# A change to a kernel

A Trainium2 kernel in raw Bass. Each change is traced through the code before it is run; then its result is given, and at the end why.

## The inputs

From the reference program:

~~~python
kernel_name = 'mk_prb_d1_jaxref_r8_654f49'
~~~

The reference program's inputs, by name, type and shape:

~~~text
L0_attn_x: float32 [2, 1024, 128]
L0_attn_Wq: float32 [128, 128]
L0_attn_Wk: float32 [128, 128]
L0_attn_Wv: float32 [128, 128]
L0_attn_Wo: float32 [128, 128]
L0_attn_lambda_q1: float32 [8]
L0_attn_lambda_k1: float32 [8]
L0_attn_lambda_q2: float32 [8]
L0_attn_lambda_k2: float32 [8]
L0_ffn_W1: float32 [128, 32]
L0_ffn_b1: float32 [32]
L0_ffn_W2: float32 [32, 8]
L0_ffn_b2: float32 [8]
L0_ffn_Wa: float32 [8, 128, 512]
L0_ffn_Wb: float32 [8, 512, 128]
~~~

## The kernel

This version passes the check below. Parts that the changes do not touch are left out, as marked.

~~~python
from contextlib import ExitStack
import math
import numpy as np
import concourse.bass as bass
from concourse import mybir
ALU = mybir.AluOpType
ACT = mybir.ActivationFunctionType
F32 = mybir.dt.float32
F32R = mybir.dt.float32r
I32 = mybir.dt.int32
AX = mybir.AxisListType
P = 128
BATCH, SEQ = 2, 1024
TOKENS = BATCH * SEQ
TILES = TOKENS // P
TB = SEQ // P
BANK = 512
CHUNKS = TOKENS // BANK
CB = SEQ // BANK
HEADS, SUBHEADS, DQ, DV = 8, 16, 8, 16
# ... lines 21 to 25 left out
QUAD = 32
GJ = P // QUAD
GB = SUBHEADS // GJ
GROUPS = BATCH * GB
PROD_ROWS = 3 * DQ
MAX_ROW = PROD_ROWS
ZONES, TOP_K, FF, ROUTER = 8, 3, 512, 32
FC = FF // P
PICKS = TOP_K * BATCH
UZ = CB * FC
UNITS = PICKS * UZ
H_LEAD = 3
H_BUFS = 4
# ... lines 39 to 46 left out
KQ_OWN, KQ_BUFS = 3, 5
LEAD_BANKS = 3
LEAD = UNITS * LEAD_BANKS // GJ
SLOTS = 2 * ALL_UNITS + 2 * GROUPS
MAX_STEPS = 116
# ... lines 52 to 58 stand in the diff
def half_slot(hx):
    return min(33 * hx + 44, SLOTS - 1)
def lead_slots(n):
    return [divmod(x, GJ) for x in range(n * LEAD_BANKS, (n + 1) * LEAD_BANKS)]
def lead_ring(t, k):
# ... lines 64 to 70 stand in the diff
        extra = (t % 8 == 2 and t > 2) + (t == QUADS - 1)
        for k in range(GJ + extra):
# ... lines 73 to 79 left out
def last_lead_slot(banks, steps=UNITS):
    t, k = lead_slots(steps - 1)[-1]
    return max(x for x in range(quad_slot(t) + k + 1) if SLOT_BANK[x] in banks)
# ... lines 83 to 86 left out
HEADS_AT = (MAX_STEPS + 4, MAX_STEPS + 5, ALL_STEPS - 3)
PLACE = (0, 2, 1, 3)
# ... lines 89 to 101 stand in the diff
        ps = ctx.enter_context(nc.psum_tensor("ps", [P, 8, BANK], F32))
        base = (nc.sbuf_base + 31) // 32 * 32
        ctx.enter_context(nc.sbuf_tensor("arena", [P, ARENA // 4], F32))
        def region(start, *parts):
            at, made = start, []
            for name, shape, dt in parts:
                made.append(nc.alloc_sbuf_tensor_at(name, shape, dt, offset=base + at))
# ... lines 109 to 115 stand in the diff
            ("V", [P, GROUPS * TB * 2 * QUAD], F32),
            ("xnH", [P, TOKENS], F32R), ("xnL", [P, TOKENS], F32R),
            ("Q", [P, KQ_OWN, SEQ], F32R), ("K", [P, KQ_OWN, SEQ], F32R),
            ("lam_in", [DQ, 4], F32), ("w1_in", [P, ROUTER], F32), ("b1_in", [ROUTER, 1], F32),
            ("w2_in", [ROUTER, ZONES], F32), ("b2_in", [1, ZONES], F32), ("eps", [P, 1], F32),
            ("stats", [P, TILES, 6], F32), ("mv", [P, TILES, 2], F32), ("rstd", [P, TILES], F32), ("shift", [P, TILES], F32),
# ... lines 122 to 128 stand in the diff
            ("tab", [P, 4, SEQ], F32),
            ("rope", [P, 2, BANK], F32))
# ... lines 131 to 138 stand in the diff
            ("wb_f", [P, 2, FF], F32), ("wbH", [P, 2, FF], F32R), ("wbL", [P, 2, FF], F32R),
            ("h", [P, HF_BUFS, BANK], F32), ("hH", [P, H_BUFS, BANK], F32R), ("hL", [P, H_BUFS, BANK], F32R),
# ... lines 141 to 145 left out
        assert r3b <= r3 and max(r4, r4b) <= ARENA, (ARENA, r1, r2, r3, r4, r4b)
        V = V1[:].rearrange("p (g t h d) -> p g t h d", g=GROUPS, t=TB, h=2)
# ... lines 148 to 153 stand in the diff
        k_scr = nc.dram_tensor("k_scr", (GROUPS, P, SEQ), F32, kind="Internal").ap()
        q_scr = nc.dram_tensor("q_scr", (GROUPS, P, SEQ), F32, kind="Internal").ap()
# ... lines 156 to 162 stand in the diff
            sem("scr_out"), sem("fill_out"), sem("qmax_in"), sem("out_done"))
        kq_in = [sem(f"kq_in{i}") for i in range(KQ_BUFS)]
        sp_waited, pool_waited = sem("sp_waited"), sem("pool_waited")
        fills, fills2 = sem("fills"), sem("fills2")
        zeros_done, warm, mv_done, sd_done, shift_done, xn_done, xa_done = sem("zeros_done"), sem("warm"), sem("mv_done"), sem("sd_done"), sem("shift_done"), sem("xn_done"), sem("xa_done")
        xt_done, xh_done, xl_done, id_done = sem("xt_done"), sem("xh_done"), sem("xl_done"), sem("id_done")
        wh_done, w_split = sem("wh_done"), sem("w_split")
        proj_done, rot_done, rope_done, ropeh_done, ropel_done = (
            sem("proj_done"), sem("rot_done"), sem("rope_done"), sem("ropeh_done"), sem("ropel_done"))
        v_done, v_out = sem("v_done"), sem("v_out")
        vt_ps, vt_done = sem("vt_ps"), sem("vt_done")
        pool_ps, pool_done, hid_ps, hid_sb, logit_ps, negl, expl, wsel, wb_ps, wbc_done = (
# ... lines 175 to 180 stand in the diff
        wbh_done, wb_split, h_done, hl_done = sem("wbh_done"), sem("wb_split"), sem("h_done"), sem("hl_done")
        g1_done, gelu_done, hs_free, z_out = sem("g1_done"), sem("gelu_done"), sem("hs_free"), sem("z_out")
        slot_made = [sem(f"made{j}") for j in range(GJ)]
        half_made, slot_read, neg_f_done, neg_high, neg_done = (
            sem("half_made"), sem("slot_read"), sem("neg_f_done"), sem("neg_high"), sem("neg_done"))
# ... lines 186 to 189 left out
        heads_ps, sq_done, ss_done, std_done, rcp_done, rms_done, an_done, ant_done, o_ps, o_done = (
            sem("heads_ps"), sem("sq_done"), sem("ss_done"), sem("std_done"), sem("rcp_done"), sem("rms_done"),
            sem("an_done"), sem("ant_done"), sem("o_ps"), sem("o_done"))
        block = ctx.enter_context(nc.Block())
        @block.sync
        def _(sp):
# ... lines 196 to 202 stand in the diff
                for half in range(2):
                    sp.dma_start(scr[half * GB:(half + 1) * GB].rearrange("g (j s r) t -> (g j) s r t", j=GJ, r=DQ)[:, 3],
                                 source).then_inc(fill_out, 16)
            sp.wait_ge(fills2, 1)
            fill_rows(k_scr, V1[:, 0:SEQ])
            sp.wait_ge(zeros_done, 1)
# ... lines 209 to 220 stand in the diff
            def raw_load(e, zone):
                sp.sem_inc(sp_waited, 1)
                sp.dma_start(wa_raw[:, e % 2, :], wa[zone]).then_inc(raw_in[e % 2], 16)
                sp.dma_start(wb_raw[:, e % 2, :], wb[zone]).then_inc(raw_in[e % 2], 16)
            def raw_next(e):
                sp.wait_ge(wa_split, e + 1)
                sp.sem_inc(sp_waited, 1)
                sp.wait_ge(wb_done, e + 1)
                raw_load(e + 2, zones[e + 2])
            def kq_load(i):
                sp.sem_inc(sp_waited, 1)
                sp.dma_start(Ks[i % KQ_BUFS].bitcast(F32), k_scr[i]).then_inc(kq_in[i % KQ_BUFS], 16)
                sp.dma_start(Qs[i % KQ_BUFS].bitcast(F32), q_scr[i]).then_inc(kq_in[i % KQ_BUFS], 16)
            def max_rows(hx):
                i, half = hx // 2, hx % 2
                sp.wait_ge(slot_read, half_slot(hx) + 1)
                for part, row in ((max_hl[0:16], MAX_ROW), (max_hl[16:32], MAX_ROW + 1)):
                    dst = Qs[i % KQ_BUFS][row:P:QUAD, half * BANK:(half + 1) * BANK].bitcast(F32)
# ... lines 239 to 267 stand in the diff
            sp.sem_inc(sp_waited, 1)
            for i in range(KQ_OWN, KQ_BUFS):
# ... lines 270 to 285 left out
        def _(pool):
            nc.gpsimd.memset(eps[:], EPS).then_inc(fills, 1)
            nc.gpsimd.memset(V1[:], 1.0).then_inc(fills2, 1)
            pool.wait_ge(wh_done, 1)
# ... lines 290 to 300 stand in the diff
            def rope_add(m):
                pool.wait_ge(rot_done, 2 * (m + 1))
                if m >= 2:
# ... lines 304 to 323 stand in the diff
            def wb_zone_low(e):
                par = e % 2
                pool.wait_ge(wbh_done, e + 1)
                nc.gpsimd.tensor_tensor(wbL[:, par, :], wb_f[:, par, :], wbH[:, par, :], ALU.subtract).then_inc(wb_split, 1)
# ... lines 328 to 336 left out
            def h_low(n):
                pool.wait_ge(gelu_done, n + 1)
                pool.sem_inc(pool_waited, 1)
                pool.wait_ge(hs_free, n + 1)
# ... lines 341 to 363 stand in the diff
                if n % UZ == 5 and e < PICKS:
                    wb_zone_low(e)
# ... lines 366 to 391 left out
                    shares_of_rows(s // TB - 1)
        @block.scalar
# ... lines 394 to 399 stand in the diff
            nc.scalar.activation(lt[:, 7:8], eps[:], ACT.Sqrt).then_inc(warm, 1)
            act.wait_ge(w_arr, 16)
            nc.scalar.activation(wH[:], w_in[:], ACT.Copy).then_inc(wh_done, 1)
            def root(b):
                act.wait_ge(mv_done, TB * (b + 1))
                nc.scalar.activation(rstd[:, b * TB:(b + 1) * TB], mv[:, b * TB:(b + 1) * TB, 1], ACT.Sqrt,
                                     bias=eps[:, 0:1]).then_inc(sd_done, 1)
            def normal(b):
                act.wait_ge(shift_done, b + 1)
                for n in range(b * TB + FC, (b + 1) * TB):
                    nc.scalar.activation(XN[:, n, :], X[:, n, :], ACT.Identity, scale=rstd[:, n:n + 1],
                                         bias=shift[:, n:n + 1]).then_inc(xa_done, 1)
            def xn_high(c):
# ... lines 413 to 471 stand in the diff
                    act.wait_ge(hl_done, n + 1 - HF_BUFS)
                nc.scalar.activation(h[:, n % HF_BUFS, :], ps[:, 6 + n % 2, :], ACT.Gelu_apprx_tanh).then_inc(h_done, 1)
                act.wait_ge(hs_free, n + 1)
                nc.scalar.activation(hH[:, n % H_BUFS, :], ps[:, 6 + n % 2, :], ACT.Gelu_apprx_tanh).then_inc(gelu_done, 1)
            def wb_zone_high(e):
                act.wait_ge(wb_done, e + 1)
                nc.scalar.activation(wbH[:, e % 2, :], wb_f[:, e % 2, :], ACT.Copy).then_inc(wbh_done, 1)
            def sums_copy(c):
                act.wait_ge(hs_free, H_BUFS + sum_steps(c))
                nc.scalar.activation(zT[:, c * BANK:(c + 1) * BANK], ps[:, c, :], ACT.Copy).then_inc(z_out, 1)
# ... lines 482 to 492 stand in the diff
            def exps(n, par):
                for jj in range(2):
# ... lines 495 to 504 left out
            def roots(c, end):
                act.wait_ge(ss_done, end)
                nc.scalar.activation(sd[:, c:end, :], ss[:, c:end, :], ACT.Sqrt, scale=1.0 / DV,
                                     bias=epsc[:, 0:1]).then_inc(std_done, 1)
# ... lines 509 to 528 left out
        def _(dve):
# ... lines 530 to 535 left out
            def statistics(b):
                dve.wait_ge(x_in[b], 16)
                for n in range(b * TB, (b + 1) * TB):
                    last = nc.vector.bn_stats(stats[:, n, :], X[:, n, :])
# ... lines 540 to 543 left out
            def normal(b):
                r, v, t = rstd[:, b * TB:(b + 1) * TB], lnt[:, 0, :], lnt[:, 1, :]
                dve.wait_ge(sd_done, b + 1)
                link(nc.vector.reciprocal(r, r))
                link(nc.vector.tensor_scalar(v, mv[:, b * TB:(b + 1) * TB, 1], EPS, -0.5, ALU.add, ALU.mult))
                link(nc.vector.tensor_tensor(t, r, r, ALU.mult))
                link(nc.vector.tensor_tensor(t, t, v, ALU.mult))
                link(nc.vector.scalar_tensor_tensor(r, t, 1.5, r, ALU.add, ALU.mult))
                nc.vector.scalar_tensor_tensor(shift[:, b * TB:(b + 1) * TB], mv[:, b * TB:(b + 1) * TB, 0], -1.0, r,
                                               ALU.mult, ALU.mult).then_inc(shift_done, 1)
                for n in range(b * TB, b * TB + FC):
                    nc.vector.tensor_scalar(XN[:, n, :], X[:, n, :], mv[:, n, 0:1], rstd[:, n:n + 1],
                                            ALU.subtract, ALU.mult).then_inc(xn_done, 1)
            def xn_low(c):
# ... lines 558 to 569 stand in the diff
                    nc.vector.tensor_tensor(rot[:, m % ROT_BUFS, r, :], ps[:, proj_bank(k), :],
                                            tab[:, 2 * kind + r, c * BANK:(c + 1) * BANK],
# ... lines 572 to 590 stand in the diff
                if e >= 2:
                    dve.wait_ge(hs_free, H_BUFS + UZ * (e - 1))
                w = wbc[:, e:e + 1]
                nc.vector.tensor_scalar(wb_f[:, par, :], wb_raw[:, par, :], w, None, ALU.mult).then_inc(wb_done, 1)
# ... lines 595 to 601 stand in the diff
            eq = rt[:, 128:192].rearrange("b (e j) -> b e j", j=ZONES)
            tri = cst[0:BATCH, C_TRI:C_TRI + 64].rearrange("b (e j) -> b e j", j=ZONES)
# ... lines 604 to 613 left out
            at = rt[:, 64:64 + TOP_K * ZONES].rearrange("b (r e) -> b r e", e=ZONES)
# ... lines 615 to 622 left out
            nc.vector.tensor_scalar(pick[:], rt[:, 35:35 + TOP_K], ZONES - 1.0, None, ALU.min).then_inc(pick_done, 1)
            link(nc.vector.tensor_tensor(both[:, 0], at, rt[:, 16:24].unsqueeze(1).broadcast_to([BATCH, TOP_K, ZONES]),
                                         ALU.mult))
            link(nc.vector.tensor_reduce(rt[:, 32:32 + TOP_K], both[:, 0], AX.X, ALU.add))
            link(nc.vector.tensor_reduce(rt[:, 3:4], rt[:, 32:32 + TOP_K], AX.X, ALU.add))
# ... lines 628 to 641 stand in the diff
                nc.vector.tensor_reduce(part_max[:, tile // FC % 2, j * FC + tile % FC, sh:sh + 1],
                                        ps[:, SLOT_BANK[quad_slot(t) + k], :], AX.X, ALU.max).then_inc(slot_read, 1)
# ... lines 644 to 659 left out
            def lambdas():
# ... lines 661 to 674 left out
                nc.vector.scalar_tensor_tensor(comb[:], cst[:, C_E1:C_E1 + 2 * QUAD], nlc, comb[:],
                                               ALU.mult, ALU.add).then_inc(comb_done, 1)
# ... lines 677 to 682 stand in the diff
                if part == 0:
                    dve.wait_ge(a_out, a + 1)
# ... lines 685 to 738 left out
        def _(pe):
            mm = nc.tensor.matmul
            def keep_warm(n):
                for _ in range(n):
                    mm(ps[:, 7, :], Q[:, 1, 0:P], Q[:, 1, 0:BANK], start=True, stop=True)
# ... lines 744 to 746 left out
            def turn(c):
                pe.wait_ge(xa_done if c % CB else xn_done, FC * (c // CB + 1))
                for k in range(FC):
                    last = nc.tensor.transpose(ps[:, c, k * P:(k + 1) * P], XN[:, c * FC + k, :], ident)
                last.then_inc(xt_done, 1)
            def pool_sums(b):
                for n in range(b * TB, (b + 1) * TB):
                    last = mm(ps[:, 7, 96 + b:97 + b], XN[:, n, :], cst[:, C_ONE:C_ONE + 1], start=n == b * TB,
                              stop=n == (b + 1) * TB - 1)
                last.then_inc(pool_ps, 1)
            def three(o, lh, ll, rh, rl, start, stop):
                mm(o, lh, rh, start=start, stop=False)
                mm(o, lh, rl, start=False, stop=False)
                return mm(o, ll, rh, start=False, stop=stop)
# ... lines 761 to 832 stand in the diff
                c, f, par = chunk(n), n % FC, n // UZ % 2
                t = slice(c * BANK, (c + 1) * BANK)
# ... lines 835 to 837 left out
            def second(n):
                f = n % FC
                end = n // UZ % TOP_K == TOP_K - 1 and f == FC - 1
                par, f = n // UZ % 2, slice(f * P, (f + 1) * P)
                mm(ps[:, chunk(n), :], wbH[:, par, f], hH[:, n % H_BUFS, :], start=False, stop=False, skip_group_check=True)
# ... lines 843 to 856 stand in the diff
                if SLOT_BEFORE[x] is not None:
                    pe.wait_ge(slot_read, SLOT_BEFORE[x] + 1)
                elif SLOT_BANK[x] < CB:
                    pe.wait_ge(z_out, SLOT_BANK[x] + 1)
            def half_transpose(hx):
# ... lines 862 to 865 left out
                ring_free(x)
                nc.tensor.transpose(ps[0:32, SLOT_BANK[x], 0:P], neg_max[:, hx % 2, :].bitcast(F32), ident).then_inc(half_made, 1)
# ... lines 868 to 875 stand in the diff
                if k == GJ - 1 and t % TB == 2 and t > 2:
                    half_transpose(t // TB - 1)
            def heads_sum(c):
# ... lines 879 to 882 left out
                for g in range(GB):
# ... lines 884 to 886 left out
                    last = mm(o[:, :, g // 2, :], comb[:], U[:, a * HALF_U:(a + 1) * HALF_U], start=True, stop=True)
# ... lines 888 to 893 left out
            def probs_v(s, par):
                st = s % TB
                for k in range(GJ):
                    j = PLACE[k]
                    last = mm(ps[QUAD * j:QUAD * (j + 1), B_PV, :], Vg[:, par, st, j // 2, :], E[:, s % 2, k, :],
# ... lines 899 to 907 stand in the diff
                    if a % UZ == 0:
                        pe.wait_ge(wa_split, a // UZ + 1)
# ... lines 910 to 918 stand in the diff
                second(n)
            pe.wait_ge(qmax_in, 32)
            pe.wait_ge(slot_read, last_lead_slot((0, 1)) + 1)
            pe.sem_inc(e_free, 2)
# ... lines 923 to 964 left out
            def product(c, count):
                pe.wait_ge(ant_done, count)
                for k in range(FC):
                    last = mm(ps[:, O_BANK[c], k * P:(k + 1) * P], AnT[:, (c * FC + k) * P:(c * FC + k + 1) * P],
# ... lines 969 to 982 left out
def shape_constants():
    c = np.zeros((P, C_END), np.float32)
    r = np.arange(P)
    c[:, C_ID:C_ID + P] = np.eye(P)
    for j in range(GJ):
        for i in range(QUAD):
            c[QUAD * j + i, (C_E0 if j % 2 == 0 else C_E1) + (j // 2) * QUAD + i] = 1
    for b in range(BATCH):
        c[b, C_SEL + b * P:C_SEL + (b + 1) * P] = 1
# ... lines 992 to 998 stand in the diff
    sv = (np.arange(0, DQ, 2, dtype=np.float32) + np.float32(0.4 * DQ)) / np.float32(1.4 * DQ)
    scale = sv[None, :].astype(np.float64) ** ((pos - SEQ // 2) / 512.0)[:, None]
    scale = np.concatenate([scale, scale], axis=-1)
    sign = np.where(np.arange(DQ) % 2 == 0, -1.0, 1.0)[None, :]
# ... lines 1003 to 1014 stand in the diff
        "x": g["L0_attn_x"].reshape(TOKENS, P),
# ... lines 1016 to 1021 left out
        "b2": g["L0_ffn_b2"].reshape(1, ZONES),
# ... lines 1023 to 1028 stand in the diff
    nc = bacc.Bacc("TRN2", target_bir_lowering=False, num_devices=1)
    args = [nc.dram_tensor(k, v.shape, mybir.dt.from_np(v.dtype), kind="ExternalInput").ap() for k, v in arrays.items()]
# ... lines 1031 to 1034 left out
~~~

## The check

Each version is built for the chip and then run in the instruction-level simulator with its race detector on. The run must end, and the outputs must be finite and agree with the reference within bounds. A version can fail by a data race, a semaphore race, a deadlock, NaN or inf, wrong values, a read of memory that it has not written, or a refusal by the build. The simulator fills memory that was never written with NaN and refuses most reads of bytes that still belong to an earlier tile.

## Change 1, to the kernel above

~~~diff
--- before.py
+++ after.py
@@ -52,7 +52,7 @@
 NB = BANK // QUAD
 HALF_U = NB * DV
 ARENA = 206 * 1024
-C_ID, C_E0, C_E1, C_SEL, C_TRI, C_PLACE, C_ZONE, C_ONE, C_END = 0, 128, 192, 256, 512, 576, 600, 624, 752
+C_ID, C_E0, C_E1, C_SEL, C_TRI, C_PLACE, C_ZONE, C_ONE, C_K1, C_END = 0, 128, 192, 256, 512, 576, 600, 624, 752, 753
 RING, B_PV = (4, 5, 7), 6
 def quad_slot(t):
     return 4 * t + max(0, (t - 3) // 8)
@@ -64,7 +64,7 @@
     if t >= LEAD:
         return RING
     n = (GJ * t + k) // LEAD_BANKS
-    return (4, 5, 2, 3) if n < 22 else (4, 5, 3, 0) if n < 26 else (4, 5, 0, 1)
+    return (4, 5, 2) if n < 22 else (4, 5, 0) if n < 26 else (4, 5, 0, 1)
 def ring_tables():
     banks, before, last = [], [], {}
     for t in range(QUADS):
@@ -89,13 +89,20 @@
 TAIL_ORDER = (0, 1, 3, 2)
 HEADS_BANK = RING + (0,)
 O_BANK = (1, 2, 3, B_PV)
+PROJ = ((0, 0), (1, 0), (1, 1), (0, 1), (0, 2), (0, 3), (1, 2), (1, 3))
+PROJ_BANK = ((4, 5), (6, 0), (1, 4), (5, 6))
+STRIP_BANK = (0, 0, 1, 1)
+X_BANK = 3
+V_BANK = (2, 3, X_BANK, X_BANK)
+BESIDE = {0: ("value", 2), 2: ("turn", 2), 4: ("value", 3), 6: ("turn", 3)}
+BESIDE.update({8 + 2 * k: ("project", 8 + k) for k in range(8)})
 def proj_bank(k):
-    return 4 + (k % 3 if k < 14 else k % 2)
+    return PROJ_BANK[k // 2][k % 2] if k < 8 else X_BANK
 def sum_steps(c):
     return UZ * TOP_K * (c // CB + 1) - FC * (CB - 1 - c % CB)
 def strip(j):
     return slice(QUAD * j, QUAD * (j + 1))
-def build(nc, x, wqkv, wo, lam, w1, b1, w2, b2, wa, wb, consts, tables, out):
+def build(nc, x, wqkv, wo, lam, w1, b1, w2, b2, wa, wb, consts, strips, tables, out):
     with ExitStack() as ctx:
         def sem(name):
             return ctx.enter_context(nc.semaphore(name))
@@ -109,7 +116,7 @@
                 at += (4 * math.prod(shape[1:]) + 31) // 32 * 32
             return made, at
         (X, cst, wo_in, identR, XN, V1, xnH, xnL, Q, K, lam_in, w1_in, b1_in, w2_in, b2_in, eps, stats, mv, rstd, shift,
-         ss, sd, pooled, hid, rt, wbc, pick, lam_p, lam_e, lt, epsc, limit, lnt, comb, part_max, neg_f, neg_max, max_hl), r1 = region(
+         ss, sd, pooled, hid, rt, wbc, pick, lam_p, lam_e, lt, epsc, limit, lnt, comb, sel, part_max, neg_f, neg_max, max_hl), r1 = region(
             0,
             ("X", [P, TILES, P], F32), ("cst", [P, C_END], F32), ("wo_in", [P, P], F32),
             ("identR", [P, P], F32R), ("XN", [P, TILES, P], F32),
@@ -122,7 +129,7 @@
             ("ss", [P, CHUNKS, QUAD], F32), ("sd", [P, CHUNKS, QUAD], F32), ("pooled", [P, BATCH], F32), ("hid", [ROUTER, BATCH], F32), ("rt", [BATCH, 256], F32),
             ("wbc", [P, PICKS], F32), ("pick", [BATCH, TOP_K], I32), ("lam_p", [DQ, 2], F32), ("lam_e", [P, 2], F32),
             ("lt", [P, 8], F32), ("epsc", [P, 1], F32), ("limit", [P, 1], F32), ("lnt", [P, 2, TB], F32), ("comb", [P, 2 * QUAD], F32),
-            ("part_max", [P, 2, 16, 2], F32), ("neg_f", [P, 2, 16], F32),
+            ("sel", [QUAD, 4, P], F32R), ("part_max", [P, 2, 16, 2], F32), ("neg_f", [P, 2, 16], F32),
             ("neg_max", [P, 2, 2 * 16], F32R), ("max_hl", [2 * 16, 2, P], F32R))
         (tab, rope), r2 = region(
             r1,
@@ -131,8 +138,7 @@
         (ropeH, ropeL, w_in, wH, wL), r3 = region(
             r2, ("ropeH", [P, 2, SEQ], F32R), ("ropeL", [P, 2, SEQ], F32R),
             ("w_in", [P, 5, P], F32), ("wH", [P, 5, P], F32R), ("wL", [P, 5, P], F32R))
-        (zT, Vg), r3b = region(
-            r2, ("zT", [P, TOKENS], F32), ("Vg", [P, 2, TB, 2, QUAD], F32))
+        (Vg,), r3b = region(r2, ("Vg", [P, 2, TB, 2, QUAD], F32))
         (wa_raw, wb_raw, waH, waL, wb_f, wbH, wbL, h, hH, hL, rot, vT), r4 = region(
             r3, ("wa_raw", [P, 2, FF], F32), ("wb_raw", [P, 2, FF], F32),
             ("waH", [P, 2, FF], F32R), ("waL", [P, 2, FF], F32R),
@@ -148,6 +154,7 @@
         ident = cst[:, C_ID:C_ID + P]
         ones = cst[:, C_ONE:C_ONE + P]
         RES = XN
+        zT = XN[:].rearrange("p n d -> p (n d)")
         Qs = [Q[:, i, :] for i in range(KQ_OWN)] + [xnH[:, 0:SEQ], xnL[:, 0:SEQ]]
         Ks = [K[:, i, :] for i in range(KQ_OWN)] + [xnH[:, SEQ:], xnL[:, SEQ:]]
         sq = [V1[:, k * BANK:(k + 1) * BANK] for k in range(2)]
@@ -156,7 +163,7 @@
         def products(th):
             return AT[:, th, :].rearrange("p (k c) -> p k c", c=QUAD)[:, :, 0:DV]
         x_in = [sem(f"x_in{b}") for b in range(BATCH)]
-        c_in, w_arr, s_in = sem("c_in"), sem("w_arr"), sem("s_in")
+        c_in, w_arr, s_in, sel_in = sem("c_in"), sem("w_arr"), sem("s_in"), sem("sel_in")
         tab_in = [sem("tab_q"), sem("tab_k")]
         raw_in = [sem(f"raw_in{i}") for i in range(2)]
         scr_out, fill_out, qmax_in, out_done = (
@@ -175,6 +182,8 @@
             sem("pool_ps"), sem("pool_done"), sem("hid_ps"), sem("hid_sb"), sem("logit_ps"),
             sem("negl"), sem("expl"), sem("wsel"), sem("wb_ps"), sem("wbc_done"))
         pick_done = sem("pick_done")
+        strip_ps, strip_out = sem("strip_ps"), sem("strip_out")
+        sel_done = sem("sel_done")
         lam_prod, lam_ps, lam_exp, comb_done = sem("lam_prod"), sem("lam_ps"), sem("lam_exp"), sem("comb_done")
         dch = sem("dch")
         wah_done, wa_split, wb_done = sem("wah_done"), sem("wa_split"), sem("wb_done")
@@ -196,7 +205,6 @@
             for b in range(BATCH):
                 sp.dma_start(X[:, b * TB:(b + 1) * TB, :],
                              x[b * SEQ:(b + 1) * SEQ, :].rearrange("(n p) d -> p n d", p=P)).then_inc(x_in[b], 16)
-            sp.wait_ge(x_in[1], 16)
             for kind in range(2):
                 sp.dma_start(tab[:, 2 * kind:2 * kind + 2, :], tables[:, 2 * kind:2 * kind + 2, :]).then_inc(tab_in[kind], 16)
             def fill_rows(scr, source):
@@ -209,12 +217,13 @@
             fill_rows(q_scr, Q[:, 1, :].bitcast(F32))
             def scratch(n):
                 b, kind = n // 2, n % 2
-                sp.wait_ge(ropel_done, CB * (n + 1))
+                sp.wait_ge(ropel_done, (4, 3, 6, 8)[n])
+                g0 = 1 if b == 0 else 0
                 for part, places in ((ropeH, ((0, 1), (0, 2))[kind]), (ropeL, ((2,), (1,))[kind])):
                     for s in places:
-                        dst = (q_scr, k_scr)[kind][b * GB:(b + 1) * GB].rearrange(
+                        dst = (q_scr, k_scr)[kind][b * GB + g0:(b + 1) * GB].rearrange(
                             "g (j s r) t -> (g j) s r t", j=GJ, r=DQ)[:, s]
-                        sp.dma_start(dst, part[:, n % 2, :].bitcast(F32)).then_inc(scr_out, 16)
+                        sp.dma_start(dst, part[g0 * GJ * DQ:, n % 2, :].bitcast(F32)).then_inc(scr_out, 16)
             def picked(e):
                 b, place = e // TOP_K, e % TOP_K
                 return sp.value_load(pick[b:b + 1, place:place + 1], min_val=0, max_val=ZONES - 1)
@@ -239,29 +248,29 @@
                     sp.dma_start(dst.rearrange("j (t c) -> j t c", c=P), part[:, half, :].bitcast(F32)).then_inc(qmax_in, 16)
                 sp.wait_ge(qmax_in, 32 * (hx + 1))
                 sp.sem_inc(sp_waited, 1)
+            sp.wait_ge(pick_done, 2)
+            zones = [picked(0)]
+            raw_load(0, zones[0])
+            zones += [picked(1)]
+            raw_load(1, zones[1])
+            scratch(1)
+            sp.wait_ge(scr_out, 48)
             scratch(0)
-            sp.wait_ge(scr_out, 48)
-            scratch(1)
-            sp.wait_ge(pick_done, 2)
-            zones = [picked(0), picked(1)]
-            raw_load(0, zones[0])
-            raw_load(1, zones[1])
+            zones += [picked(e) for e in range(2, PICKS)]
             sp.wait_ge(fill_out, 64)
             sp.sem_inc(sp_waited, 1)
             sp.wait_ge(scr_out, 48 * 2)
-            kq_load(0)
-            zones += [picked(e) for e in range(2, PICKS)]
             for i in range(1, KQ_OWN):
                 kq_load(i)
             raw_next(0)
+            raw_next(1)
+            raw_next(2)
+            max_rows(0)
             scratch(2)
             sp.wait_ge(scr_out, 48 * 3)
-            raw_next(1)
+            raw_next(3)
             scratch(3)
             sp.wait_ge(scr_out, 48 * 4)
-            raw_next(2)
-            max_rows(0)
-            raw_next(3)
             for hx in range(1, 4):
                 max_rows(hx)
             sp.wait_ge(g1_done, UNITS)
@@ -290,11 +299,12 @@
             nc.gpsimd.tensor_tensor(wL[:], w_in[:], wH[:], ALU.subtract).then_inc(w_split, 1)
             def wa_zone(e):
                 par = e % 2
-                pool.wait_ge(raw_in[par], 32 * (e // 2 + 1))
-                if e >= 2:
-                    pool.wait_ge(g1_done, UZ * (e - 1))
-                    pool.sem_inc(pool_waited, 1)
-                nc.gpsimd.tensor_copy(waH[:, par, :], wa_raw[:, par, :]).then_inc(wah_done, 1)
+                if e:
+                    pool.wait_ge(raw_in[par], 32 * (e // 2 + 1))
+                    if e >= 2:
+                        pool.wait_ge(g1_done, UZ * (e - 1))
+                        pool.sem_inc(pool_waited, 1)
+                    nc.gpsimd.tensor_copy(waH[:, par, :], wa_raw[:, par, :]).then_inc(wah_done, 1)
                 pool.wait_ge(wah_done, e + 1)
                 nc.gpsimd.tensor_tensor(waL[:, par, :], wa_raw[:, par, :], waH[:, par, :],
                                         ALU.subtract).then_inc(wa_split, 1)
@@ -304,20 +314,13 @@
                     pool.wait_ge(ropel_done, m - 1)
                 nc.gpsimd.tensor_tensor(rope[:, m % 2, :], rot[:, m % ROT_BUFS, 0, :], rot[:, m % ROT_BUFS, 1, :],
                                         ALU.add).then_inc(rope_done, 1)
-            def rope_high(m):
-                n, c = m // CB, m % CB
-                pool.wait_ge(rope_done, m + 1)
-                if c == 0:
+            def rope_low(m):
+                kind, c = PROJ[m]
+                n, c = 2 * (c // CB) + kind, c % CB
+                pool.wait_ge(ropeh_done, m + 1)
+                if m >= 4 and c == 0:
                     pool.sem_inc(pool_waited, 1)
-                    pool.wait_ge(scr_out, 48 * (n - 1))
-                nc.gpsimd.tensor_copy(ropeH[:, n % 2, c * BANK:(c + 1) * BANK],
-                                      rope[:, m % 2, :]).then_inc(ropeh_done, 1)
-            def rope_low(m):
-                n, c = m // CB, m % CB
-                pool.wait_ge(ropeh_done, m + 1)
-                if n >= 2 and c == 0:
-                    pool.sem_inc(pool_waited, 1)
-                    pool.wait_ge(scr_out, 48 * (n - 1))
+                    pool.wait_ge(scr_out, 48 * 2)
                 nc.gpsimd.tensor_tensor(ropeL[:, n % 2, c * BANK:(c + 1) * BANK], rope[:, m % 2, :],
                                         ropeH[:, n % 2, c * BANK:(c + 1) * BANK],
                                         ALU.subtract).then_inc(ropel_done, 1)
@@ -341,23 +344,23 @@
                 nc.gpsimd.tensor_tensor(hL[:, n % H_BUFS, :], h[:, n % HF_BUFS, :], hH[:, n % H_BUFS, :],
                                         ALU.subtract).then_inc(hl_done, 1)
             rope_add(0)
-            for m in range(1, 4):
-                rope_add(m)
-                rope_low(m - 1)
+            rope_add(1)
+            rope_low(0)
+            rope_low(1)
+            rope_add(2)
+            rope_add(3)
+            rope_low(2)
+            wa_zone(0)
             rope_low(3)
-            rope_add(4)
-            rope_low(4)
-            wa_zone(0)
-            rope_add(5)
-            rope_low(5)
-            wa_zone(1)
             wb_zone_low(0)
             for n in range(UNITS):
                 h_low(n)
-                if n in (3, 7):
-                    rope_add(6 + n // FC)
-                    rope_high(6 + n // FC)
-                    rope_low(6 + n // FC)
+                if n == 1:
+                    wa_zone(1)
+                if n in (11, 15, 19, 23):
+                    rope_add(4 + (n - 11) // 4)
+                if n in (14, 18, 22, 26):
+                    rope_low(4 + (n - 14) // 4)
                 e = n // UZ + 1
                 if e >= 2 and n % UZ == 2 and e < PICKS:
                     wa_zone(e)
@@ -394,6 +397,7 @@
         def _(act):
             act.dma_start(cst[:], consts).then_inc(c_in, 16)
             act.dma_start(w_in[:], wqkv).then_inc(w_arr, 16)
+            act.dma_start(h[0:QUAD, 0, :], strips).then_inc(sel_in, 16)
             for dst, src in ((w1_in, w1), (b1_in, b1), (w2_in, w2), (b2_in, b2), (lam_in, lam), (wo_in, wo)):
                 act.dma_start(dst[:], src).then_inc(s_in, 16)
             act.wait_ge(fills, 1)
@@ -413,59 +417,70 @@
                 act.wait_ge(xt_done, c + 1)
                 nc.scalar.activation(xnH[:, c * BANK:(c + 1) * BANK], ps[:, c, :], ACT.Copy).then_inc(xh_done, 1)
             def rope_high(m):
-                n, c = m // CB, m % CB
+                kind, c = PROJ[m]
+                n, c = 2 * (c // CB) + kind, c % CB
                 act.wait_ge(rope_done, m + 1)
-                if n >= 2 and c == 0:
-                    act.wait_ge(scr_out, 48 * (n - 1))
+                if m >= 4 and c == 0:
+                    act.wait_ge(scr_out, 48 * 2)
                 nc.scalar.activation(ropeH[:, n % 2, c * BANK:(c + 1) * BANK], rope[:, m % 2, :],
                                      ACT.Copy).then_inc(ropeh_done, 1)
+            def strip_evacuate(m):
+                kind, c = PROJ[m]
+                act.wait_ge(strip_ps, m + 1)
+                dst, src = (Qs, Ks)[kind][0][:, c * BANK:(c + 1) * BANK], ps[:, STRIP_BANK[m], :]
+                if kind:
+                    nc.scalar.activation(dst, src, ACT.Identity, bias=cst[:, C_K1:C_K1 + 1]).then_inc(strip_out, 1)
+                else:
+                    nc.scalar.activation(dst, src, ACT.Copy).then_inc(strip_out, 1)
             def values_turn(c):
                 act.wait_ge(vt_ps, c + 1)
                 if c >= 2:
                     act.wait_ge(v_done, c - 1)
-                nc.scalar.activation(vT[:, c % 2, :], ps[:, c, :], ACT.Copy).then_inc(vt_done, 1)
+                nc.scalar.activation(vT[:, c % 2, :], ps[:, V_BANK[c], :], ACT.Copy).then_inc(vt_done, 1)
             def values_out(c):
                 act.wait_ge(v_done, c + 1)
                 for k in range(FC):
                     last = nc.scalar.activation(
                         V[:, c // CB * GB:(c // CB + 1) * GB, (c % CB) * FC + k, :, 0:DV],
-                        ps[:, c, k * P:(k + 1) * P].rearrange("p (g h d) -> p g h d", g=GB, h=2), ACT.Copy)
+                        ps[:, V_BANK[c], k * P:(k + 1) * P].rearrange("p (g h d) -> p g h d", g=GB, h=2), ACT.Copy)
                 last.then_inc(v_out, 1)
+            act.wait_ge(c_in, 16)
+            nc.scalar.activation(identR[:], ident, ACT.Copy).then_inc(id_done, 1)
+            act.wait_ge(sel_in, 16)
+            nc.scalar.activation(sel[:].rearrange("p k m -> p (k m)"), h[0:QUAD, 0, :], ACT.Copy).then_inc(sel_done, 1)
             root(0)
-            act.wait_ge(c_in, 16)
             normal(0)
             xn_high(0)
             xn_high(1)
             root(1)
+            act.wait_ge(lam_ps, 1)
+            nc.scalar.activation(lam_e[:], ps[:, 3, 0:2], ACT.Exp).then_inc(lam_exp, 1)
             normal(1)
-            rope_high(0)
             xn_high(2)
             xn_high(3)
-            rope_high(1)
+            rope_high(0)
             act.wait_ge(pool_ps, BATCH)
             nc.scalar.activation(pooled[:], ps[:, 7, 96:96 + BATCH], ACT.Copy, scale=1.0 / SEQ).then_inc(pool_done, 1)
             act.wait_ge(hid_ps, 1)
             act.wait_ge(s_in, 16 * 6)
             nc.scalar.activation(hid[:], ps[0:ROUTER, 7, 8:8 + BATCH], ACT.Tanh, bias=b1_in[:, 0:1]).then_inc(hid_sb, 1)
-            rope_high(2)
-            act.wait_ge(lam_ps, 1)
-            nc.scalar.activation(lam_e[:], ps[:, 7, 32:34], ACT.Exp).then_inc(lam_exp, 1)
             act.wait_ge(negl, 1)
             nc.scalar.activation(rt[:, 8:16], ps[0:BATCH, 7, 16:16 + ZONES], ACT.Exp, bias=rt[:, 0:1]).then_inc(expl, 1)
-            rope_high(3)
+            rope_high(1)
             values_turn(0)
             values_turn(1)
+            strip_evacuate(0)
+            nc.scalar.activation(lt[:, 4:5], eps[:], ACT.Gelu_apprx_tanh).then_inc(warm, 1)
             act.wait_ge(fills2, 1)
             act.wait_ge(fill_out, 64)
             values_out(0)
             values_out(1)
-            nc.scalar.activation(identR[:], ident, ACT.Copy).then_inc(id_done, 1)
-            rope_high(4)
-            values_turn(2)
-            values_turn(3)
-            values_out(2)
-            values_out(3)
-            rope_high(5)
+            rope_high(2)
+            strip_evacuate(1)
+            rope_high(3)
+            act.wait_ge(raw_in[0], 32)
+            nc.scalar.activation(waH[:, 0, :], wa_raw[:, 0, :], ACT.Copy).then_inc(wah_done, 1)
+            strip_evacuate(2)
             def gelu(n):
                 act.wait_ge(g1_done, n + 1)
                 if n >= HF_BUFS:
@@ -482,11 +497,19 @@
             wb_zone_high(0)
             for n in range(UNITS):
                 gelu(n)
+                if n == 0:
+                    strip_evacuate(3)
+                kind, at = BESIDE.get(n - 2, (None, 0))
+                if kind == "value":
+                    values_turn(at)
+                elif kind == "turn":
+                    values_out(at)
+                if n in (14, 18, 22, 26):
+                    rope_high(4 + (n - 14) // 4)
                 if n % UZ == 5 and n // UZ + 1 < PICKS:
                     wb_zone_high(n // UZ + 1)
                 for c in range(CHUNKS - 1):
                     if n == sum_steps(c) + 2:
-                        act.wait_ge(scr_out, 48 * 2 * BATCH)
                         sums_copy(c)
             nc.scalar.activation(lt[:, 6:7], eps[:], ACT.Exp).then_inc(warm, 1)
             sums_copy(CHUNKS - 1)
@@ -558,12 +581,13 @@
                 dve.wait_ge(xh_done, c + 1)
                 nc.vector.tensor_tensor(xnL[:, c * BANK:(c + 1) * BANK], ps[:, c, :],
                                         xnH[:, c * BANK:(c + 1) * BANK], ALU.subtract).then_inc(xl_done, 1)
-            def rotary(m):
-                kind, c = (m // CB) % 2, m % CB
-                for r in range(2):
+            def rotary(m, parts=(0, 1)):
+                kind, c = PROJ[m]
+                c = c % CB
+                for r in parts:
                     k = 2 * m + r
                     dve.wait_ge(proj_done, k + 1)
-                    if m % CB == 0 and r == 0 and m < 2 * CB:
+                    if m < 2 and r == 0:
                         dve.wait_ge(tab_in[kind], 16)
                     if m >= ROT_BUFS:
                         dve.wait_ge(rope_done, m - ROT_BUFS + 1)
@@ -572,19 +596,18 @@
                                             ALU.mult).then_inc(rot_done, 1)
             statistics(0)
             moments(0)
+            dve.wait_ge(s_in, 16 * 6)
+            nc.vector.tensor_tensor(lam_p[:], lam_in[:, 0:4:2], lam_in[:, 1:4:2], ALU.mult).then_inc(lam_prod, 1)
             normal(0)
             statistics(1)
             xn_low(0)
             moments(1)
             xn_low(1)
+            normal(1)
             rotary(0)
-            normal(1)
+            xn_low(2)
             rotary(1)
-            xn_low(2)
             xn_low(3)
-            dve.wait_ge(s_in, 16 * 6)
-            nc.vector.tensor_tensor(lam_p[:], lam_in[:, 0:4:2], lam_in[:, 1:4:2], ALU.mult).then_inc(lam_prod, 1)
-            rotary(2)
             def wb_zone(e):
                 par = e % 2
                 dve.wait_ge(raw_in[par], 32 * (e // 2 + 1))
@@ -595,7 +618,6 @@
             dve.wait_ge(logit_ps, 1)
             nc.vector.tensor_reduce(rt[:, 0:1], ps[0:BATCH, 7, 16:16 + ZONES], AX.X, ALU.max,
                                     negate=True).then_inc(negl, 1)
-            rotary(3)
             dve.wait_ge(expl, 1)
             e_, p_ = rt[:, 8:16], rt[:, 16:24]
             gt = rt[:, 64:128].rearrange("b (e j) -> b e j", j=ZONES)
@@ -628,14 +650,12 @@
             link(nc.vector.reciprocal(rt[:, 4:5], rt[:, 3:4]))
             nc.vector.tensor_scalar(rt[:, 48:48 + TOP_K], rt[:, 32:32 + TOP_K], rt[:, 4:5], None,
                                     ALU.mult).then_inc(wsel, 1)
-            rotary(4)
+            rotary(2)
             dve.wait_ge(wb_ps, 1)
             nc.vector.tensor_copy(wbc[:], ps[:, 7, 64:64 + PICKS]).then_inc(wbc_done, 1)
             dve.wait_ge(wbc_done, 1)
-            rotary(5)
+            rotary(3)
             wb_zone(0)
-            for m in range(6, 8):
-                rotary(m)
             def reduce_slot(t, k):
                 tile, sh, j = t // 2, t % 2, PLACE[k]
                 dve.wait_ge(slot_made[j], t + 1)
@@ -677,6 +697,9 @@
             for n in range(UNITS):
                 for t, k in lead_slots(n):
                     reduce_slot(t, k)
+                kind, at = BESIDE.get(n, (None, 0))
+                if kind == "project":
+                    rotary(at // 2, (at % 2,))
                 if n % UZ == 2 and n // UZ + 1 < PICKS:
                     wb_zone(n // UZ + 1)
             def query_rows(a, th, part):
@@ -761,72 +784,85 @@
             pe.wait_ge(w_split, 1)
             def project(k):
                 m, r = k // 2, k % 2
-                kind, c = (m // CB) % 2, (m // (2 * CB)) * CB + m % CB
+                kind, c = PROJ[m]
                 pe.wait_ge(xl_done, c + 1)
-                if k >= 3:
-                    pe.wait_ge(rot_done, k - 2 + (k >= 14))
+                if 5 <= k < 8:
+                    pe.wait_ge(rot_done, k - 4)
+                elif k == 8:
+                    pe.wait_ge(v_out, CHUNKS)
+                elif k > 8:
+                    pe.wait_ge(rot_done, k)
                 t = slice(c * BANK, (c + 1) * BANK)
                 three(ps[:, proj_bank(k), :], wH[:, 2 * kind + r, :], wL[:, 2 * kind + r, :], xnH[:, t], xnL[:, t],
                       True, True).then_inc(proj_done, 1)
+            def strip_rows(m):
+                kind, c = PROJ[m]
+                pe.wait_ge(ropel_done, m + 1)
+                if m in (0, 2):
+                    pe.wait_ge(rot_done, 4 + m // 2)
+                else:
+                    pe.wait_ge(strip_out, m)
+                if m == 0:
+                    pe.wait_ge(sel_done, 1)
+                t = slice(c * BANK, (c + 1) * BANK)
+                mm(ps[:, STRIP_BANK[m], :], sel[:, 2 * kind, :], ropeH[0:QUAD, kind, t], start=True, stop=False)
+                mm(ps[:, STRIP_BANK[m], :], sel[:, 2 * kind + 1, :], ropeL[0:QUAD, kind, t], start=False,
+                   stop=True).then_inc(strip_ps, 1)
             def values(c):
-                pe.wait_ge(xl_done, c + 1)
+                pe.wait_ge(xl_done, max(c, V_BANK[c]) + 1)
+                if c >= 2:
+                    pe.wait_ge(v_out, c)
                 t = slice(c * BANK, (c + 1) * BANK)
-                three(ps[:, c, :], wH[:, 4, :], wL[:, 4, :], xnH[:, t], xnL[:, t], True, True).then_inc(vt_ps, 1)
+                three(ps[:, V_BANK[c], :], wH[:, 4, :], wL[:, 4, :], xnH[:, t], xnL[:, t], True, True).then_inc(vt_ps, 1)
             def values_turn(c):
                 pe.wait_ge(vt_done, c + 1)
                 for k in range(FC):
-                    last = nc.tensor.transpose(ps[:, c, k * P:(k + 1) * P], vT[:, c % 2, k * P:(k + 1) * P], ident)
+                    last = nc.tensor.transpose(ps[:, V_BANK[c], k * P:(k + 1) * P], vT[:, c % 2, k * P:(k + 1) * P], ident)
                 last.then_inc(v_done, 1)
             turn(0)
             turn(1)
-            keep_warm(4)
+            pe.wait_ge(lam_prod, 1)
+            mm(ps[:, 3, 0:2], cst[0:DQ, C_ONE:C_ONE + P], lam_p[:], start=True, stop=True).then_inc(lam_ps, 1)
             pool_sums(0)
             pe.wait_ge(w_split, 1)
-            for k in range(4):
-                project(k)
+            project(0)
+            project(1)
+            project(2)
             turn(2)
+            project(3)
+            pe.wait_ge(lam_exp, 1)
             turn(3)
             pool_sums(1)
             project(4)
-            project(5)
             pe.wait_ge(pool_done, 1)
             pe.wait_ge(s_in, 16 * 6)
             mm(ps[0:ROUTER, 7, 8:8 + BATCH], w1_in[:], pooled[:], start=True, stop=True).then_inc(hid_ps, 1)
-            project(6)
-            pe.wait_ge(lam_prod, 1)
+            project(5)
             pe.wait_ge(hid_sb, 1)
-            mm(ps[:, 7, 32:34], cst[0:DQ, C_ONE:C_ONE + P], lam_p[:], start=True, stop=True).then_inc(lam_ps, 1)
-            pe.wait_ge(lam_exp, 1)
             mm(ps[0:BATCH, 7, 16:16 + ZONES], hid[:], w2_in[:], start=True, stop=False)
             mm(ps[0:BATCH, 7, 16:16 + ZONES], cst[0:1, C_ONE:C_ONE + BATCH], b2_in[:], start=False,
                stop=True).then_inc(logit_ps, 1)
-            project(7)
             values(0)
             values(1)
-            project(8)
-            project(9)
+            strip_rows(0)
+            project(6)
+            project(7)
             values_turn(0)
             values_turn(1)
-            project(10)
-            values(2)
-            values(3)
             pe.wait_ge(wsel, 1)
             for b in range(BATCH):
                 last = mm(ps[:, 7, 64 + b * TOP_K:64 + (b + 1) * TOP_K], cst[0:BATCH, C_SEL + b * P:C_SEL + (b + 1) * P],
                           rt[:, 48:48 + TOP_K], start=True, stop=True)
             last.then_inc(wb_ps, 1)
-            project(11)
-            project(12)
-            values_turn(2)
-            values_turn(3)
-            pe.wait_ge(v_out, CB)
+            strip_rows(1)
+            strip_rows(2)
             pe.wait_ge(id_done, 1)
             def start_sum(c):
                 t = slice(c * BANK, (c + 1) * BANK)
                 mm(ps[:, c, :], identR[:], xnH[:, t], start=True, stop=False, skip_group_check=True)
                 return mm(ps[:, c, :], identR[:], xnL[:, t], start=False, stop=False, skip_group_check=True)
-            start_sum(0)
-            start_sum(1).then_inc(hs_free, H_BUFS)
+            pe.wait_ge(strip_out, 2)
+            start_sum(0).then_inc(hs_free, H_BUFS)
             def chunk(n):
                 return CB * (n // (UZ * TOP_K)) + n % UZ // FC
             def first(n):
@@ -843,14 +879,12 @@
                 mm(ps[:, chunk(n), :], wbL[:, par, f], hH[:, n % H_BUFS, :], start=False, stop=False, skip_group_check=True)
                 mm(ps[:, chunk(n), :], wbH[:, par, f], hL[:, n % H_BUFS, :], start=False, stop=end,
                    skip_group_check=True).then_inc(hs_free, 1)
-            for k in range(13, 16):
-                project(k)
-            pe.wait_ge(rot_done, 12)
-            pe.wait_ge(v_out, CHUNKS)
+            pe.wait_ge(rot_done, 8)
             pe.wait_ge(wa_split, 1)
             first(0)
             pe.wait_ge(wbc_done, 1)
             first(1)
+            strip_rows(3)
             pe.wait_ge(gelu_done, 1)
             first(2)
             def ring_free(x):
@@ -868,8 +902,11 @@
             def max_slot(t, k):
                 tile, sh, j = t // 2, t % 2, PLACE[k]
                 g, x = tile // TB, quad_slot(t) + k
-                if tile % TB == 0 and sh == 0 and k == 0:
-                    pe.wait_ge(kq_in[g % KQ_BUFS], 32 * (g // KQ_BUFS + 1))
+                if g == 0:
+                    if k == 0 and t in (0, 1, TB):
+                        pe.wait_ge(strip_out, (2, 3, 4)[(0, 1, TB).index(t)])
+                elif tile % TB == 0 and sh == 0 and k == 0:
+                    pe.wait_ge(kq_in[g % KQ_BUFS], 32 * (g // KQ_BUFS + (1 if g % KQ_BUFS else 0)))
                 ring_free(x)
                 mm(ps[:, SLOT_BANK[x], :], Qs[g % KQ_BUFS][strip(j), tile % TB * P:(tile % TB + 1) * P],
                    Ks[g % KQ_BUFS][strip(j), sh * BANK:(sh + 1) * BANK], start=True, stop=True).then_inc(slot_made[j], 1)
@@ -899,9 +936,15 @@
                               start=(st == 0), stop=(st == TB - 1), skip_group_check=True)
                 last.then_inc(e_free, 1)
             for n in range(UNITS):
+                if n == 1:
+                    pe.wait_ge(strip_out, 4)
+                    start_sum(1)
                 for c in range(CB, CHUNKS):
                     if n == UZ * TOP_K + (c - CB) * FC:
-                        pe.wait_ge(slot_read, last_lead_slot((c,)) + 1)
+                        if c == X_BANK:
+                            pe.wait_ge(rot_done, 16)
+                        else:
+                            pe.wait_ge(slot_read, last_lead_slot((c,)) + 1)
                         start_sum(c)
                 a = n + H_LEAD
                 if a < UNITS:
@@ -910,9 +953,16 @@
                     pe.wait_ge(gelu_done, n + H_LEAD - 1)
                     first(a)
                 if n == 0:
-                    pe.wait_ge(rot_done, 4 * BATCH * CB)
+                    pe.wait_ge(v_out, CB)
                 for t, k in lead_slots(n):
                     max_slot(t, k)
+                kind, at = BESIDE.get(n, (None, 0))
+                if kind == "value":
+                    values(at)
+                elif kind == "turn":
+                    values_turn(at)
+                elif kind == "project":
+                    project(at)
                 if n % UZ == 0:
                     pe.wait_ge(wb_split, n // UZ + 1)
                 pe.wait_ge(hl_done, n + 1)
@@ -992,7 +1042,14 @@
     c[0:BATCH, C_PLACE:C_ZONE] = np.repeat(np.arange(TOP_K), ZONES)
     c[0:BATCH, C_ZONE:C_ONE] = np.tile(np.arange(ZONES), TOP_K)
     c[0:BATCH, C_TRI:C_TRI + 64] = (np.arange(ZONES)[None, :] < np.arange(ZONES)[:, None]).reshape(-1)
-    c[:, C_ONE:] = 1
+    c[:, C_ONE:C_K1] = 1
+    c[:, C_K1] = r % QUAD >= PROD_ROWS
+    strips = np.zeros((QUAD, 4, P), np.float32)
+    for j in range(GJ):
+        for i in range(DQ):
+            for kind, places in ((0, (0, 1)), (1, (2,)), (2, (0, 2)), (3, (1,))):
+                for at in places:
+                    strips[DQ * j + i, kind, QUAD * j + DQ * at + i] = 1
     inv_freq = np.float32(1) / np.float32(10000) ** (np.arange(0, DQ, 2, dtype=np.float32) / np.float32(DQ))
     pos = np.arange(SEQ, dtype=np.float32)
     freqs = np.repeat(pos[:, None] * inv_freq[None, :], 2, axis=-1).astype(np.float64)
@@ -1003,12 +1060,12 @@
     q = scale * DQ ** -0.5
     t = np.stack([np.cos(freqs) * q, np.sin(freqs) * sign * q, np.cos(freqs) / scale, np.sin(freqs) * sign / scale])
     t = np.tile(t.transpose(2, 0, 1), (SUBHEADS, 1, 1)).astype(np.float32)
-    return c, np.ascontiguousarray(t)
+    return c, strips, np.ascontiguousarray(t)
 def kernel(**inputs):
     import concourse.bacc as bacc
     from concourse.bass_utils import run_bass_kernel_spmd
     g = {k: np.asarray(v) for k, v in inputs.items()}
-    consts, tables = shape_constants()
+    consts, strips, tables = shape_constants()
     swap = np.arange(P) ^ 1
     wq, wk, wv = g["L0_attn_Wq"], g["L0_attn_Wk"], g["L0_attn_Wv"]
     arrays = {
@@ -1023,6 +1080,7 @@
         "wa": g["L0_ffn_Wa"],
         "wb": g["L0_ffn_Wb"].reshape(ZONES, FC, P, P).transpose(0, 2, 1, 3).reshape(ZONES, P, FF),
         "consts": consts,
+        "strips": strips.reshape(QUAD, 4 * P),
         "tables": tables,
     }
     arrays = {f"in_{k}": np.ascontiguousarray(v) for k, v in arrays.items()}
~~~

### Trace

1. Hunks in order.
- `C_K1` at 752, `C_END` 753. Lead ring becomes (4,5,2), then (4,5,0), then (4,5,0,1).
- New `PROJ`, `PROJ_BANK`, `STRIP_BANK`, `X_BANK` 3, `V_BANK`, `BESIDE`.
- New input `strips` and buffer `sel`. `zT` becomes a view of `XN`. `Vg` moves to the start of `ropeH`.
- New semaphores `sel_in`, `strip_ps`, `strip_out`, `sel_done`.
- SP: reordered `scratch`, `raw_next` and `max_rows`. `kq_load(0)` and the `x_in[1]` wait are gone.
- Pool: `waH` of zone 0 leaves, `rope_high` leaves, rope work moves to n 11..26.
- ACT: loads strips, builds `sel`, evacuates strips, copies `waH` 0, drops the `scr_out` 192 wait.
- DVE: rotary order, and `lam_p` early.
- PE: `strip_rows`, new banks, new waits, beside work in the loop.
- Host: `strips` and the K1 column.

2. Operands. `h[0:QUAD, 0, :]` is 32 x 512 and `strips` is 32 x 512. ACT waits `sel_in` 16 before copying to `sel`. ACT itself later writes `h` slot 0 in `gelu(0)`, behind its wait for `strip_ps` 1, which PE raises in `strip_rows(0)` after waiting for the `sel` copy. PE waits `sel_done` 1 in `strip_rows(0)`. The order in `arrays` (consts, strips, tables) matches the `build` signature. Both strip matmuls have K=32 at partition 0 and a 512-column fp32 output, one bank.

3. Are the strip values right? Partition (g*4+j)*8+r of rope holds group g, so group 0 is partitions 0..31. The `strips` kinds put q high at places 0,1, q low at 2, k high at 0,2, k low at 1, as `scratch` does. K rows 24..31 get bias 1 from `r % QUAD >= PROD_ROWS`, and the q rows there are 0. `scratch` with g0=1 copies 96 partitions into 12 (g j) rows of 8; the shapes agree.

4. Early PSUM banks. k0..k7 use banks 4,5,6,0,1,4,5,6.
- `project(3)` on bank 0 needs `xl_done` 1, which ends the reads of `turn(0)`.
- `project(4)` on bank 1 needs `xl_done` 2.
- k=5 waits `rot_done` 1 (k0, bank 4), k=6 waits 2 (bank 5), k=7 waits 3 (bank 6).
- lam uses bank 3, and `turn(3)` waits `lam_exp` 1. `values(0)` on bank 2 waits `xl_done` 3; `values(1)` on bank 3 waits 4.
- `strip_rows(0)` on bank 0 waits `rot_done` 4 (k3). `strip_rows(2)` on bank 1 waits 5 (k4). Strips 1 and 3 wait `strip_out` 1 and 3. `start_sum(0)` waits `strip_out` 2; `start_sum(1)` waits 4.

The Trainium skill's PSUM page makes two engines on one bank and quadrant an error; each handover above has a wait.

5. Does the prologue deadlock? PE needs `lam_prod`, which DVE gives after `moments(0)` and `s_in`. ACT `root(1)` needs `moments(1)`, which follows `xn_low(0)`, fed by `xn_high(0)`. ACT `normal(1)` needs DVE `normal(1)`, which stands before `rotary(0)`. `rotary(1)` needs `project(3)`, behind `turn(2)`, which needs only `xn_done` 8. `rope_low(2)` needs `rope_add(3)`, so `rot_done` 8: DVE `rotary(3)` after `wb_ps`, which PE issues before `strip_rows(1)`. ACT waits `strip_ps` 2 before `rope_high(3)`, and that strip needs only `ropel_done` 2 and `strip_out` 1. `wa_zone(0)` waits `wah_done` 1 from ACT after `rope_high(3)`; `strip_evacuate(2)` follows. `raw_load(0)` needs only the picks. No cycle appears.

6. `wah_done` has two incrementers. ACT raises it to 1; Pool waits 1 before its own second increment, so they are ordered. SP reuses `wa_raw` after `wa_split` 1, which follows both readers.

7. Beside work on bank 3.
- n=0: `values(2)` waits `v_out` 2. n=2: `values_turn(2)` needs ACT's n=2 `values_turn`, behind `gelu(2)`. PE already waited `gelu_done` 4.
- n=4: `values(3)` waits `v_out` 3, given at ACT n=4 before `gelu(5)`; PE already waited 6.
- n=6: likewise, `gelu_done` 8. n=8: `project(8)` waits `v_out` 4.
- n=10..22: `project(k)` waits `rot_done` k. DVE runs the matching half at the same n, with k=15 last.
- `start_sum(3)` at n=28 waits `rot_done` 16. The lead ring never names bank 3.

Bank 2 slots at n=0 wait `v_out` 2, though values 0 needs only 1. Bank 2 ends by n=21; `start_sum(2)` at 24 waits `last_lead_slot`.

8. Bank 0 enters the ring at n=22. `ring_free` waits `z_out` 1, from `sums_copy(0)` at ACT n=22, needing `hs_free` 24, which is `second(19)`. Bank 1 enters at n=26 with `z_out` 2, needing `hs_free` 28, which is `second(23)`. Both are behind PE's position.

9. Late rope. `rope_add(4)` at Pool n=11 needs `rot_done` 10 (DVE n=10); ACT `rope_high(4)` at n=14; `rope_low(4)` at n=14 after `ropeh_done` 5. The last, m=7, gives add at 23 and low at 26. Overwriting buffer n%2 waits `scr_out` 96. Could other increments meet 96? SP issues `scratch(2)` only after 96, so no. `scratch` thresholds (4,3,6,8) match `PROJ`: k of batch 0 is m=1,2, q is m=0,3.

10. SP order. `raw_next(2)` needs `wa_split` 3 and `wb_done` 3, both at n=10. `max_rows(0)` needs `slot_read` 45, about n=15. `scratch(2)` needs n=18; `raw_next(3)` needs n=18, serving n=34. `scratch(3)` needs n=26. No stall closes on itself.

11. Group 0 operands: t=0 waits `strip_out` 2 (q half 0, k half 0), t=1 waits 3 (k half 1), t=8 waits 4 (q half 1). g=5 waits `kq_in[0]` 32, its first load; g=6 waits 64.

12. Does the removed `scr_out` 192 wait expose `Vg`? `Vg` is 2*8*2*32*4 = 4096 bytes, exactly `ropeH[:, 0]`. Its last DMA reader is `scratch(2)`. SP waits 144 before `raw_next(3)`, whose load feeds `raw_in[1]`, waited by Pool and DVE at n=34. That orders later writers behind the read. The writer of `Vg` is left out.

13. `zT` over `XN`: PE's turns and pool sums end before the loop, and ACT has waited on later PE semaphores. `RES` is also `XN`; the tail lines are left out. Chunk c of both covers columns 512c..512c+511, so a per-chunk tail is consistent.

14. Is `lt[:, 4:5]` free? `lambdas` is left out, so this stays open. Arena growth is 2048 for `sel` plus 32 for `cst`. `HF_BUFS`, `ROT_BUFS` and the second overlay are left out, so the total cannot be formed.

15. Weighing: no printed line gives a fault. The riskiest new access is the strip and value traffic through banks 0 to 3, closed by `strip_out`, `v_out` and `rot_done` 16. The `zT`/`RES` alias and `lt[:, 4:5]` remain partly unseen. The forecast is a pass.

Verdict before the run: it passes the check (chance of passing: 77 in 100).

### Result

The version passed the check. It also gave the right result on a Trainium2 chip.

## Why change 1 passed

A near version failed with a data race:

~~~text
PsumBankConflict: PSUM bank conflict (core 0): Activation READ(ps) and the earlier PE WRITE(ps) both use PSUM bank 7, partitions 0-31, and nothing orders them: the earlier instruction is PE instruction #79 and engine Activation is only synchronized with PE instructions through #78.
Prior Instruction I-3525 :  PE Matmult wait:S[lam_prod]>=1 out=[dt.float32@ps_set+3616:[[4096, 128], [1, 2]]] in=[dt.float32@lam_p_76_set:[[2, 8], [1, 2]], dt.float32@cst_50_set+624:[[753, 8], [1, 128]]] start_tensor_calc=True stop_tensor_calc=True tile_size=(32, 128) tile_position=(0, 0)  update:S[lam_ps]++1
[cut]
~~~

From that version to this one (the hunks that bear on the fault; 4 others are left out):

~~~diff
--- before.py
+++ after.py
@@ -454,5 +454,6 @@
             xn_high(1)
             root(1)
-            nc.scalar.activation(lt[:, 5:6], eps[:], ACT.Tanh).then_inc(warm, 1)
+            act.wait_ge(lam_ps, 1)
+            nc.scalar.activation(lam_e[:], ps[:, 3, 0:2], ACT.Exp).then_inc(lam_exp, 1)
             normal(1)
             xn_high(2)
@@ -464,6 +465,4 @@
             act.wait_ge(s_in, 16 * 6)
             nc.scalar.activation(hid[:], ps[0:ROUTER, 7, 8:8 + BATCH], ACT.Tanh, bias=b1_in[:, 0:1]).then_inc(hid_sb, 1)
-            act.wait_ge(lam_ps, 1)
-            nc.scalar.activation(lam_e[:], ps[:, 7, 32:34], ACT.Exp).then_inc(lam_exp, 1)
             act.wait_ge(negl, 1)
             nc.scalar.activation(rt[:, 8:16], ps[0:BATCH, 7, 16:16 + ZONES], ACT.Exp, bias=rt[:, 0:1]).then_inc(expl, 1)
@@ -597,4 +597,6 @@
             statistics(0)
             moments(0)
+            dve.wait_ge(s_in, 16 * 6)
+            nc.vector.tensor_tensor(lam_p[:], lam_in[:, 0:4:2], lam_in[:, 1:4:2], ALU.mult).then_inc(lam_prod, 1)
             normal(0)
             statistics(1)
@@ -607,6 +609,4 @@
             rotary(1)
             xn_low(3)
-            dve.wait_ge(s_in, 16 * 6)
-            nc.vector.tensor_tensor(lam_p[:], lam_in[:, 0:4:2], lam_in[:, 1:4:2], ALU.mult).then_inc(lam_prod, 1)
             def wb_zone(e):
                 par = e % 2
@@ -822,4 +822,6 @@
             turn(0)
             turn(1)
+            pe.wait_ge(lam_prod, 1)
+            mm(ps[:, 3, 0:2], cst[0:DQ, C_ONE:C_ONE + P], lam_p[:], start=True, stop=True).then_inc(lam_ps, 1)
             pool_sums(0)
             pe.wait_ge(w_split, 1)
@@ -829,4 +831,5 @@
             turn(2)
             project(3)
+            pe.wait_ge(lam_exp, 1)
             turn(3)
             pool_sums(1)
@@ -835,9 +838,6 @@
             pe.wait_ge(s_in, 16 * 6)
             mm(ps[0:ROUTER, 7, 8:8 + BATCH], w1_in[:], pooled[:], start=True, stop=True).then_inc(hid_ps, 1)
-            pe.wait_ge(lam_prod, 1)
-            mm(ps[:, 7, 32:34], cst[0:DQ, C_ONE:C_ONE + P], lam_p[:], start=True, stop=True).then_inc(lam_ps, 1)
             project(5)
             pe.wait_ge(hid_sb, 1)
-            pe.wait_ge(lam_exp, 1)
             mm(ps[0:BATCH, 7, 16:16 + ZONES], hid[:], w2_in[:], start=True, stop=False)
             mm(ps[0:BATCH, 7, 16:16 + ZONES], cst[0:1, C_ONE:C_ONE + BATCH], b2_in[:], start=False,
~~~

The easiest place to break is the handover of one PSUM bank between PE and ACT in the routing chain. The near version issued `mm(ps[:, 7, 32:34], ...)` right after the `hid_ps` matmul, with only `lam_prod` waited. ACT's bank 7 read on partitions 0-31 is the Tanh on `ps[0:ROUTER, 7, 8:8 + BATCH]`; of PE's semaphores the last it had waited for was `hid_ps`. The message says ACT is synchronized through PE #78 while #79, whose output is `ps_set+3616` (7*512+32), also writes bank 7. The columns differ, but the rule, from the PSUM skill page and the message, goes by bank and partitions.

Here the lambda product goes to `ps[:, 3, 0:2]`, ahead of `pool_sums(0)`. ACT reads it after `act.wait_ge(lam_ps, 1)`, and `pe.wait_ge(lam_exp, 1)` holds `turn(3)`, the next writer of bank 3. After the `hid_ps` matmul PE now runs `project(5)` in bank 4, and the next bank 7 write stands behind `pe.wait_ge(hid_sb, 1)`. The other bank 7 reads in the routing chain are closed by `pool_done`, `negl` and `expl` through `wsel`, and `wbc_done`.

The trace in hindsight. The forecast was right. Step 4 comes nearest: it closes bank 3 with "`turn(3)` waits `lam_exp` 1". It never traces bank 7 through the pooled, hidden and logit reads, where the near version failed, and step 15 places the main risk in "banks 0 to 3". Step 8's 24 and 28 hold (4 + 20, 4 + 24), as do step 12's 4096 bytes. Step 10's "about n=15" is a loose count: the forty-fourth lead slot falls at n=14. Steps 12 to 14 rested partly on left-out lines; the pass settles their doubts about `Vg`, the `zT`/`RES` alias, `lt[:, 4:5]` and the arena total for this run.

To carry over. When small matmul results share a PSUM bank, check for each PE write that every ACT or DVE read of that bank, at any column, is either signalled back to PE before the write or waits for it. Do this again whenever a matmul moves within the PE stream.
